# A change to a kernel

A Trainium2 kernel in raw Bass. Each change is traced through the code before it is run; then its result is given, and at the end why.

## The inputs

The reference program's inputs, by name, type and shape:

~~~text
x: float32 [1, 128, 256]
ctx_1024: float32 [1, 12544, 256]
mask_BxS2_ff1: float32 [1, 12544]
mask_BxSxS2_bk0: bool [1, 128, 12544]
L0_xattn_gamma_x: float32 [256]
L0_xattn_beta_x: float32 [256]
L0_xattn_gamma_l: float32 [256]
L0_xattn_beta_l: float32 [256]
L0_xattn_Wq: float32 [256, 512]
L0_xattn_Wkv: float32 [256, 1024]
L0_xattn_Wo: float32 [512, 256]
L0_attn_W_in: float32 [1024, 256]
L0_attn_conv_w: float32 [512, 1, 4]
L0_attn_conv_b: float32 [512]
L0_attn_A_log: float32 [512, 16]
L0_attn_D: float32 [512]
L0_attn_W_out: float32 [256, 512]
L0_ffn_shared_w1: float32 [256, 1024]
L0_ffn_shared_b1: float32 [1024]
L0_ffn_shared_w2: float32 [1024, 256]
L0_ffn_shared_b2: float32 [256]
L0_ffn_router_w: float32 [256, 8]
L0_ffn_router_b: float32 [8]
L0_ffn_exp_w1: float32 [8, 256, 1024]
L0_ffn_exp_b1: float32 [8, 1024]
L0_ffn_exp_w2: float32 [8, 1024, 256]
L0_ffn_exp_b2: float32 [8, 256]
L1_xattn_wq: float32 [256, 256]
L1_xattn_bq: float32 [256]
L1_xattn_wk: float32 [256, 256]
L1_xattn_bk: float32 [256]
L1_xattn_wv: float32 [256, 256]
L1_xattn_bv: float32 [256]
L1_attn_time_mix_k: float32 [1, 1, 256]
L1_attn_time_mix_v: float32 [1, 1, 256]
L1_attn_time_mix_r: float32 [1, 1, 256]
L1_attn_time_mix_g: float32 [1, 1, 256]
L1_attn_time_decay: float32 [16]
L1_attn_time_faaaa: float32 [16]
L1_attn_W_r: float32 [256, 256]
L1_attn_W_k: float32 [256, 256]
L1_attn_W_v: float32 [256, 256]
L1_attn_W_g: float32 [256, 256]
L1_attn_W_o: float32 [256, 256]
L1_attn_ln_w: float32 [256]
L1_attn_ln_b: float32 [256]
L1_ffn_W1: float32 [8, 256, 1024]
L1_ffn_b1: float32 [8, 1024]
L1_ffn_W2: float32 [8, 1024, 256]
L1_ffn_b2: float32 [8, 256]
L1_ffn_Wr: float32 [256, 8]
L1_ffn_br: float32 [8]
L2_xattn_ln_g: float32 [256]
L2_xattn_ln_b: float32 [256]
L2_xattn_w_in: float32 [1024, 256]
L2_xattn_wp_w1: float32 [128, 256]
L2_xattn_wp_b1: float32 [128]
L2_xattn_wp_ln_g: float32 [128]
L2_xattn_wp_ln_b: float32 [128]
L2_xattn_wp_w2: float32 [3, 128]
L2_xattn_wp_b2: float32 [3]
L2_xattn_w_out: float32 [256, 1024]
L2_xattn_b_out: float32 [256]
L2_attn_W_in: float32 [256, 1024]
L2_attn_W_conv: float32 [512, 1, 4]
L2_attn_b_conv: float32 [512]
L2_attn_W_xproj: float32 [512, 48]
L2_attn_W_dt: float32 [16, 512]
L2_attn_b_dt: float32 [512]
L2_attn_A_log: float32 [512, 16]
L2_attn_D: float32 [512]
L2_attn_W_out: float32 [512, 256]
L2_ffn_w1: float32 [256, 128]
L2_ffn_b1: float32 [128]
L2_ffn_w2: float32 [128, 8]
L2_ffn_b2: float32 [8]
L2_ffn_expert_W: float32 [8, 256, 256]
L2_ffn_expert_b: float32 [8, 256]
L3_attn_Wq: float32 [256, 256]
L3_attn_bq: float32 [256]
L3_attn_Wk: float32 [256, 256]
L3_attn_bk: float32 [256]
L3_attn_Wv: float32 [256, 256]
L3_attn_bv: float32 [256]
L3_ffn_W1: float32 [8, 256, 1024]
L3_ffn_b1: float32 [8, 1024]
L3_ffn_W2: float32 [8, 1024, 256]
L3_ffn_b2: float32 [8, 256]
~~~

## The kernel

This version passes the check below. Parts that the changes do not touch are left out, as marked.

~~~python
from contextlib import ExitStack
import numpy as np
import concourse.bass as bass
from concourse import mybir
P = 128
DIM = 256
DC = DIM // P
BANK = 512
EPS = 1e-5
ALU = mybir.AluOpType
ACT = mybir.ActivationFunctionType
AX = mybir.AxisListType
# ... lines 13 to 16 left out
TILES = 7
# ... lines 18 to 29 left out
class Stage:
# ... lines 31 to 36 left out
    def sb(self, name, shape, dt=F32):
        return self.memory.enter_context(self.nc.sbuf_tensor(f"{self.name}_{name}", shape, dt))
    def psum(self, name, banks=1):
        shape = [P, BANK] if banks == 1 else [P, banks, BANK]
        return self.memory.enter_context(self.nc.psum_tensor(f"{self.name}_{name}", shape, F32))
    def sem(self, name):
        if name not in self.sems:
            self.sems[name] = self.memory.enter_context(self.nc.semaphore(f"{self.name}_{name}"))
        return self.sems[name]
# ... lines 46 to 59 left out
    S.unstarted = []
def after(eng, sem, n):
    eng.wait_ge(sem, n + 1)
class Link:
    def __init__(self, eng, sem):
        self.eng, self.sem, self.n = eng, sem, 0
# ... lines 66 to 71 left out
        self.sem, self.total = sem, 0
# ... lines 73 to 75 left out
def run_ahead(eng, steps, first, both, second, started=False):
# ... lines 77 to 83 left out
def norm_vector(dve, link, S, tag, x, xn, w, rows=P):
# ... lines 85 to 92 left out
def norm_scalar(act, S, tag, w, rows=P):
    act.wait_ge(S.sem(tag + "_var"), 1)
    act.activation(w[:rows, 9:10], w[:rows, 8:9], ACT.Sqrt).then_inc(S.sem(tag + "_std"), 1)
def turn_tensor(pe, S, tag, xn, ps, ident, ready=None):
    pe.wait_ge(S.sem(ready or tag + "_xn"), 1)
    for c in range(DC):
        last = pe.transpose(ps[:, c * P:(c + 1) * P], xn[:, c * P:(c + 1) * P], ident[:, :])
# ... lines 100 to 124 left out
    act.activation(probs, probs, ACT.Exp, accum_out=w[:, 1:2]).then_inc(S.sem(tag + "_exp"), 1)
class ExpertWeights:
    def __init__(self, nc, name, pairs, depth=4, small=()):
        self.S, self.pairs, self.depth = Stage(nc, name + "w"), pairs, depth
        self.small, self.loads = {}, Loads(self.S.sem("small"))
        for key, shape, parts in small:
# ... lines 131 to 134 left out
        S, k = self.S, e % self.depth
# ... lines 136 to 143 left out
        for buffer, parts in self.small.values():
# ... lines 145 to 158 left out
        S, k, last = self.S, e % self.depth, None
# ... lines 160 to 168 left out
        S, last = self.S, None
# ... lines 170 to 175 left out
    def output(self, pe, e, hT, out, whole=True):
        S, k, last = self.S, e % self.depth, None
# ... lines 178 to 181 left out
        for f in range(8):
            last = pe.matmul(out, hT[:, f, :], self.w2[k][:, f, :], start=(whole and f == 0), stop=(whole and f == 7),
                             skip_group_check=not whole)
# ... lines 185 to 187 left out
        self.S = Stage(nc, name)
# ... lines 189 to 191 left out
        for buffer, pieces in self.buffers:
# ... lines 193 to 200 left out
def l3_attn(nc, A, R):
    H, HD = 16, 16
    R.experts = ExpertWeights(nc, "l3f", [(A["L3_ffn_W1"][e], A["L3_ffn_W2"][e]) for e in range(8)], small=[
        ("b1r", [64, P], [(slice(0, 64), A["L3_ffn_b1"].rearrange("e (f p) -> (e f) p", p=P))]),
        ("b2", [8, DIM], [(slice(0, 8), A["L3_ffn_b2"])])])
    with Stage(nc, "l3a") as S:
        w, bias = R.ahead.tensors()
# ... lines 208 to 210 left out
        pt, pqk, pv = S.psum("pt"), S.psum("pqk"), S.psum("pv")
# ... lines 212 to 229 left out
                dve.tensor_tensor(e[:, :], s[:, :], top[:, :], ALU.subtract).then_inc(S.sem("shifted"), 1)
# ... lines 231 to 241 left out
                act.wait_ge(S.sem("shifted"), 1)
# ... lines 243 to 263 left out
        steps = S.sb("steps", [P, 2, LIM])
# ... lines 265 to 269 left out
        pt, pm = S.psum("pt"), S.psum("pm")
        ph = [S.psum(f"ph{b}", 2) for b in range(2)]
        py = [S.psum(f"py{b}") for b in range(2)]
# ... lines 273 to 342 left out
class KeyStats:
# ... lines 344 to 347 left out
    def __init__(self, nc, S, A, R, mem, rows):
        def sb(name, shape, dt=F32):
            return mem.enter_context(nc.sbuf_tensor(f"{S.name}_stats_{name}", shape, dt))
        self.total, self.minus = [sb(n, [P, R.keys // P]) for n in ("total", "minus")]
        self.junk = [sb(f"junk{t}", [P, DIM]) for t in range(self.BY_SCALAR)]
        self.S, self.R, self.M = S, R, R.keys // CHUNK
# ... lines 354 to 361 left out
        self.bank = mem.enter_context(nc.psum_tensor(f"{S.name}_stats_bank", [P, BANK], F32))
    def sem(self, n):
        return self.S.sem("stats_" + n)
# ... lines 365 to 379 left out
    def squares_about_mean(self, act, m):
# ... lines 381 to 392 left out
        for t in range(self.BY_SCALAR):
            last = act.activation(self.junk[t][:, :], self.raw[b][:, t, :], ACT.Square,
                                  bias=self.minus[:, first + t:first + t + 1],
# ... lines 396 to 398 left out
        at = self.pieces[k]
        last = at.stop // TILES
# ... lines 401 to 414 left out
        at = self.pieces[k]
# ... lines 416 to 418 left out
        at = self.pieces[k]
# ... lines 420 to 422 left out
        at = self.pieces[k]
# ... lines 424 to 431 left out
        at = self.pieces[k]
# ... lines 433 to 437 left out
        self.S = S
# ... lines 439 to 443 left out
        self.rs = [S.sb(f"max_rs{b}", [P, MAX_CHUNK]) for b in range(2)]
        self.cs = [S.sb(f"max_cs{b}", [P, 2, MAX_CHUNK]) for b in range(2)]
    def sem(self, n):
        return self.S.counted("max_" + n)
# ... lines 448 to 456 left out
def rotated_keys(nc, S, A, R, qb, w_k, bias_k, other, top, chunks, seed, loads):
    nc = S.nc
    steps = R.keys // MAX_CHUNK // 2
    raw, rs, cs = loads.raw, loads.rs, loads.cs
# ... lines 461 to 463 left out
    HEADS = 4
    with ExitStack() as mem:
        def sb(name, shape, dt=F32):
            return mem.enter_context(nc.sbuf_tensor(f"{S.name}_max_{name}", shape, dt))
        def ps(name, banks=1):
            shape = [P, BANK] if banks == 1 else [P, banks, BANK]
            return mem.enter_context(nc.psum_tensor(f"{S.name}_max_{name}", shape, F32))
# ... lines 471 to 479 left out
        psc = ps("ps", HEADS)
        sem = lambda n: S.counted("max_" + n)
        number = lambda b, i: 2 * i + b
        with nc.Block() as block:
# ... lines 484 to 587 left out
            def _(act):
                def other_keys(b, i, c):
# ... lines 590 to 592 left out
                    act.activation(k1[b][:, c, :], p1[:, 0:MAX_CHUNK], ACT.Identity,
                                   bias=bias1[:, c:c + 1]).then_inc(sem("k1_read"), 1)
# ... lines 595 to 623 left out
            def _(pe):
                def project(out, w, b, cols, x):
# ... lines 626 to 629 left out
                def block_of_keys(b, i, p):
# ... lines 631 to 636 left out
                    project(pa[p], w_k, b, slice(p * P, (p + 1) * P), xin).then_inc(sem("a_proj"), 1)
                def other_keys(b, i, c):
# ... lines 639 to 641 left out
                    project(p1, w1, b, slice(c * P, (c + 1) * P), raw).then_inc(sem("k1_proj"), 1)
                def scores(b, i, p):
                    after(pe, sem(f"kb{b}"), 2 * i + p + 1)
                    after(pe, sem(f"copied{1 - p}"), 2 * number(b, i) + 2 * p)
                    for ab in range(2):
                        for hh in range(HEADS):
                            rows = slice(32 * hh, 32 * hh + 32)
                            last = pe.matmul(psc[:, hh, 0:MAX_CHUNK], qb[rows, 2 * ab + p, :], kb[b][rows, 2 * ab + p, :],
                                             start=(ab == 0), stop=(ab == 1))
                    last.then_inc(sem(f"scored{b}"), 1)
# ... lines 652 to 668 left out
            def _(pool):
# ... lines 670 to 675 left out
                def combine(b, i, p):
# ... lines 677 to 682 left out
                    pool.tensor_tensor(kf[b][:, p, :], terms[p][:, 0, :], terms[p][:, 1, :], ALU.subtract).then_inc(
                        sem(f"differences{p}"), 1)
                    pool.tensor_tensor(kf[b][:, 2 + p, :], terms[p][:, 2, :], terms[p][:, 3, :], ALU.add).then_inc(
                        sem(f"sums{p}"), 1)
# ... lines 687 to 701 left out
        g, ab, to = head_rows(n)
# ... lines 703 to 705 left out
        g, ab, to = head_rows(n)
# ... lines 707 to 714 left out
        self.S, self.rows, self.qT, self.copies = S, rows, qT, copies
# ... lines 716 to 740 left out
class KeyChunks:
    def __init__(self, nc, S, A, R, mem, heads, kc, kt_src, v_src, project, masks):
        def sb(name, shape, dt=F32):
            return mem.enter_context(nc.sbuf_tensor(f"{S.name}_att_{name}", shape, dt))
        self.S, self.masks, self.wide = S, masks, heads == 8
# ... lines 746 to 751 left out
        self.kt = [sb(f"kt{b}", [P, kc, CHUNK]) if self.wide else sb(f"kt{b}", [STACK + 3, 16, CHUNK], BF16)
                   for b in range(2)]
        self.kt_count = 16 * 4 if self.wide else 16 * len(PARTS_OF_K)
        self.vin = [sb(f"vin{b}", [P, DC, CHUNK] if project else [P, TILES, DIM]) for b in range(2)]
        if masks == "query_key":
            self.mq = [sb(f"mq{b}", [P, CHUNK], U8) for b in range(2)]
            self.mask_src = A["mask_qk"].rearrange("q (n k) -> n q k", k=CHUNK)
    def load(self, sp, b, i):
        sem = lambda n: self.S.counted("att_" + n)
        n = i * 2 + b
        if self.wide:
            heads_apart(sp, self.kt[b], self.kt_src[bass.ds(n, 1)].squeeze(0), sem(f"kt{b}"))
        else:
            parts_to_rows(sp, self.kt[b], self.kt_src[bass.ds(n, 1)].squeeze(0), PARTS_OF_K, sem(f"kt{b}"))
        sp.dma_start(self.vin[b][:, :, :], self.v_src[bass.ds(n, 1)].squeeze(0)).then_inc(sem(f"vin{b}"), 16)
        if self.masks == "query_key":
            sp.dma_start(self.mq[b][:, :], self.mask_src[bass.ds(n, 1)].squeeze(0)).then_inc(sem(f"mq{b}"), 16)
def attend(nc, S, R, heads, per_chunk, q, chunks, w_v, bias_v, top, masks, O, sums, last_tile=None, side=None):
    nc = S.nc
    wide = heads == 8
    vd = DIM // heads * (2 if wide else 1)
    steps = R.keys // CHUNK // 2
    octets = heads // 8
    mem = ExitStack()
    project = w_v is not None
    kt, vin, kt_count = chunks.kt, chunks.vin, chunks.kt_count
    with mem:
# ... lines 779 to 788 stand in the diff
            rs = sb("rs", [P, 2 * TILES])
        if masks == "query_key":
            mq = chunks.mq
# ... lines 792 to 798 stand in the diff
        pv = [mem.enter_context(nc.psum_tensor(f"{S.name}_att_pv{b}", [P, BANK], F32)) for b in range(2)]
        sem = lambda n: S.counted("att_" + n)
# ... lines 801 to 806 stand in the diff
        def tile_counts(i, t):
            return t % 2, i * vuses + t // 2
        def weighed(i, t, o):
            if wide or o:
                return sem(f"weighed{t % 2}"), i * vuses + t // 2
            return sem("weighed_first"), i * per_body + t
        def weighed_before(i, t, o):
            if wide or o == 0:
                return weighed(i, t, o)
            return sem(f"weighed{(t + 1) % 2}"), i * vuses + (t + 1) // 2
        with nc.Block() as block:
            @block.sync
            def _(sp):
                if not wide:
                    for b in range(2):
                        sp.dma_start(kt[b][STACK:STACK + 3, :, :], R.ones_row.unsqueeze(0).broadcast_to(
# ... lines 823 to 825 left out
                side.load(sp, 0)
                with sp.Fori(0, steps - 1) as i:
                    for b in range(2):
                        side.load(sp, 2 * i + b + 1)
                        done, n = weighed(i, TILES * (b + 1) - 1, octets - 1)
                        after(sp, done, n + 1)
                        if not project:
                            after(sp, sem(f"v_copied{b}"), i + 1)
                        if masks == "query_key":
                            after(sp, sem(f"mb{b}"), i + 1)
                        chunks.load(sp, b, i + 1)
                        side.spill(sp, i, b)
                for b in range(2):
                    if b == 0:
                        side.load(sp, 2 * (steps - 1) + b + 1)
                    side.spill(sp, steps - 1, b)
                side.finish(sp, steps)
            @block.vector
            def _(dve):
                if wide:
                    dve.tensor_copy(top_wide[:, :, :], top[:, :].unsqueeze(2).broadcast_to([P, heads, P])).then_inc(
                        S.sem("top_wide"), 1)
                dve.memset(zl[:, :], 0.0)
                if wide:
                    dve.memset(sums[:, :, :], 0.0)
                else:
                    for b in range(2):
                        dve.memset(v[b][:, :, vd:vd + 1], 1.0)
                dve.memset(zr[:, :], 0.0).then_inc(S.sem("constants"), 1)
                dve.wait_ge(S.sem("constants"), 1)
                if wide:
                    dve.wait_ge(S.sem("tops_made"), 1)
                    dve.tensor_copy(tops[:, :, :], psc[1][:, :, :].rearrange("p a (b q) -> p (a b) q", q=P)).then_inc(
                        S.sem("tops"), 1)
                    dve.wait_ge(S.sem("tops"), 1)
                else:
# ... lines 862 to 956 stand in the diff
                    shift.tensor(pe)
                if not wide:
                    pe.wait_ge(S.sem("ones_rows"), 32)
                def clear():
                    pe.wait_ge(S.sem("constants"), 1)
                    pe.matmul(O[:, :], zl[:, :], zr[:, :], start=True, stop=True)
                def values(i, t):
                    b, s = t // TILES, t % TILES
                    vb, j = tile_counts(i, t)
                    after(pe, sem(f"vin{b}"), (i + 1) * 16)
                    after(pe, sem(f"v{vb}"), j)
                    for d in range(DC):
                        last = pe.matmul(pv[vb][:, 0:heads * vd], vin[b][:, d, s * P:(s + 1) * P], w_v[:, d, :],
                                         start=(d == 0), stop=(d == DC - 1))
                    last.then_inc(sem(f"v_proj{vb}"), 1)
                def scores(i, t, o, keys=None):
                    b, s = t // TILES, t % TILES
                    u, j = octet_counts(i, t, o)
                    if o == 0 and s == 0 and keys is None:
                        after(pe, sem(f"kt{b}"), (i + 1) * kt_count)
                        if masks == "query_key":
                            after(pe, sem(f"mb{b}"), i + 1)
                    after(pe, sem(f"shifted{u}" if wide else f"probs{u}"), j)
                    if wide:
                        for c in range(4):
                            for g in range(2):
                                rows = slice(64 * g, 64 * g + 64)
                                lhs = kt[b][rows, c, s * P:(s + 1) * P] if keys is None else keys[rows, c, :]
                                last = pe.matmul(psc[u][:, g, c * P:(c + 1) * P], lhs, q[rows, c, :], start=(c == 0),
                                                 stop=(c == 3), skip_group_check=True)
                    for half in range(0 if wide else 2):
                        h0 = 8 * o + 4 * half
                        for k in range(4):
                            h = h0 + k
                            out = psc[u][:, half, k * P:(k + 1) * P]
                            if not wide:
                                last = pe.matmul(out, kt[b][:, h, s * P:(s + 1) * P], q.rows[:, h, :], start=(k == 0),
                                                 stop=(masks != "query_key" and k == 3), skip_group_check=True)
                        if masks == "query_key":
                            last = pe.matmul(psc[u][:, half, :].rearrange("p (k q) -> p k q", k=4),
                                             mb[b][:, s * P:(s + 1) * P],
                                             R.neg_big[:, :].unsqueeze(1).broadcast_to([P, 4, P]),
                                             start=False, stop=True, skip_group_check=True)
                    last.then_inc(sem(f"scores{u}"), 1)
                def weigh(i, t, o, vals=None):
                    u, j = octet_counts(i, t, o)
                    vb, jv = tile_counts(i, t)
# ... lines 1004 to 1010 stand in the diff
                            out = O[64 * (h % 2):64 * (h % 2) + vd, (h // 2) * P:(h // 2 + 1) * P]
                            lhs = vv[:, h, :]
# ... lines 1013 to 1019 stand in the diff
                    pe.wait_ge(S.sem("top_wide"), 1)
                    for h in range(heads):
                        last = pe.matmul(psc[1][:, h % 2, (h // 2) * P:(h // 2 + 1) * P], top_wide[:, h, :],
                                         R.ident[:, :], start=True, stop=True)
                    last.then_inc(S.sem("tops_made"), 1)
                else:
# ... lines 1026 to 1055 stand in the diff
            @block.gpsimd
            def _(pool):
                start_counts(pool, S)
SPLIT = CHUNK // 2
PAIRS = 2 * TILES
AHEAD_UNITS = 10
LATE_STEPS, EARLY_STEPS = (0, 0, 2, 2, 3, 3), (5, 5, 7, 7, 9, 9, 10, 10, 12, 12)
GAP_STEP, TOP_PAIR, SPLIT_STEP, FACTOR_PAIR = 4, 6, 7, 9
class SplitKeys:
    def __init__(self, nc, S, A, R, mem, src=None, halves=False, spare=None):
        def sb(name, shape, dt=F32):
            return mem.enter_context(nc.sbuf_tensor(f"{S.name}_side_{name}", shape, dt))
        self.S, self.per_chunk = S, 2 if halves else 1
        if spare is None:
            self.xin, self.rest = sb("xin", [P, DC, CHUNK]), sb("rest", [P, DC, CHUNK])
            self.kp = [sb(f"kp{b}", [P, 3, DC, CHUNK], BF16) for b in range(self.per_chunk)]
        else:
            self.xin, self.rest, part = spare.room_for_splitting()
            self.kp = [part]
        self.kf = self.xin
        self.src = (A["ctxT"].rearrange("(c p) k -> c p k", p=P) if src is None else src).rearrange(
            "c p (n k) -> n p c k", k=CHUNK)
        self.dst = R.KS.rearrange("c p (n k) -> n p c k", k=CHUNK)
    def sem(self, n):
        return self.S.counted("side_" + n)
    def load(self, sp, m):
        after(sp, self.sem("rest"), self.per_chunk * m)
        sp.sem_inc(self.S.sem("side_begun"), 1)
        sp.dma_start(self.xin[:, :, :], self.src[bass.ds(m, 1)].squeeze(0)).then_inc(self.sem("xin"), 16)
    def spill(self, sp, i, b):
# ... lines 1086 to 1088 left out
        sp.dma_start(self.dst[bass.ds(m, 1)].squeeze(0), self.parts(b).rearrange(
# ... lines 1090 to 1092 left out
    def high(self, act, i, b, c):
        m = 2 * i + b
        if c == 0:
            if len(self.kp) == 2:
                after(act, self.sem(f"spilled{b}"), i * 16)
            else:
                after(act, self.sem(f"spilled{1 - b}"), (i + b) * 16)
            after(act, self.sem("xin"), (m + 1) * 16)
        act.activation(self.parts(b)[:, 0, c, :], self.kf[:, c, :], ACT.Copy).then_inc(self.sem("high"), 1)
# ... lines 1102 to 1104 left out
    def middle_half(self, act, i, b, c):
        after(act, self.sem("rest"), 2 * (2 * i + b) + c + 1)
        act.activation(self.parts(b)[:, 1, c, :], self.rest[:, c, :], ACT.Copy).then_inc(self.sem("middle"), 1)
    def rest_half(self, dve, i, b, c):
        m = 2 * i + b
        after(dve, self.sem("high"), 2 * m + c + 1)
        after(dve, self.sem("low"), 2 * m)
        dve.tensor_tensor(self.rest[:, c, :], self.kf[:, c, :], self.parts(b)[:, 0, c, :], ALU.subtract).then_inc(
            self.sem("rest"), 1)
    def low_half(self, dve, i, b, c):
        after(dve, self.sem("middle"), 2 * (2 * i + b) + c + 1)
        parts = self.parts(b)
        dve.tensor_tensor(parts[:, 2, c, :], self.rest[:, c, :], parts[:, 1, c, :], ALU.subtract).then_inc(
            self.sem("low"), 1)
    def subtract(self, pool, i, b):
        m = 2 * i + b
        parts = self.parts(b)
        after(pool, self.sem("high"), (m + 1) * DC)
        after(pool, self.sem("low"), m)
        pool.tensor_tensor(self.rest[:, :, :], self.kf[:, :, :], parts[:, 0], ALU.subtract).then_inc(
            self.sem("rest"), 1)
        after(pool, self.sem("middle"), m + 1)
        pool.tensor_tensor(parts[:, 2], self.rest[:, :, :], parts[:, 1], ALU.subtract).then_inc(
            self.sem("low"), 1)
# ... lines 1129 to 1136 left out
        self.high = sb("first_high", [P, DC, CHUNK], BF16)
        self.vin, self.mrow = sb("first_vin", [P, DC * CHUNK]), sb("first_mrow", [P, CHUNK])
# ... lines 1139 to 1143 left out
class Heads16:
    def __init__(self, nc, S, A, R, masks):
        self.nc, self.S, self.A, self.R, self.keyed = nc, S, A, R, masks == "key"
        first = R.first
        self.high, self.kt = [first.high], [first.kt]
# ... lines 1149 to 1159 left out
    def allocate(self, mem, q_rows, proj):
        nc, S = self.nc, self.S
        def sb(name, shape, dt=F32):
            return mem.enter_context(nc.sbuf_tensor(f"{S.name}_{name}", shape, dt))
# ... lines 1164 to 1173 left out
        self.ring = [mem.enter_context(nc.psum_tensor(f"{S.name}_ring{u}", [P, BANK], F32)) for u in range(3)]
        self.pm = [mem.enter_context(nc.psum_tensor(f"{S.name}_pm{u}", [P, 2, BANK], F32)) for u in range(2)]
    def sem(self, n):
        return self.S.counted("fl_" + n)
    def load_high(self, sp, i, b):
        src, sem = self.high_src[bass.ds(i * 2 + b, 1)].squeeze(0), self.sem(f"high{b}")
        sp.dma_start(self.high[b][:, :, 0:SPLIT], src[:, :, 0:SPLIT]).then_inc(sem, 16)
        sp.dma_start(self.high[b][64:P, :, SPLIT:], src[0:64, :, SPLIT:]).then_inc(sem, 16)
        sp.dma_start(self.high[b][0:64, :, SPLIT:], src[64:P, :, SPLIT:]).then_inc(sem, 16)
    def load_values(self, sp, i, b):
        sp.dma_start(self.vin[b][:, :, :], self.v_src[bass.ds(i * 2 + b, 1)].squeeze(0)).then_inc(
            self.sem(f"vin{b}"), 16)
    def load_mask(self, sp, i, b):
# ... lines 1187 to 1189 left out
        else:
            sp.dma_start(self.mq[b][:, :], src).then_inc(self.sem(f"mq{b}"), 16)
# ... lines 1192 to 1204 left out
    def run(self, lead, q, qb, qb_turned, O, bias):
        nc, S, R, keyed, sem, q_rows = self.nc, self.S, self.R, self.keyed, self.sem, self.q_rows
        H = 16
        C = R.keys // CHUNK
        steps = C // 2
        units = 16
        high, vin, kt, mrow = self.high, self.vin, self.kt, self.mrow
# ... lines 1212 to 1216 left out
        def bodies(eng, body, unrolled=False):
# ... lines 1218 to 1243 left out
        taken, filled, weighed = [S.sem(f"fl_{n}") for n in ("taken", "filled", "weighed")]
# ... lines 1245 to 1249 left out
        with mem:
            def sb(name, shape, dt=F32):
                return mem.enter_context(nc.sbuf_tensor(f"{S.name}_{name}", shape, dt))
# ... lines 1253 to 1265 left out
            with nc.Block() as block:
                @block.sync
                def _(sp):
# ... lines 1269 to 1283 left out
                    def body(i, b):
                        m = 2 * i + b
                        i1, b1 = ahead(i, b, 1)
                        i2, b2 = ahead(i, b, 2)
                        if exists(i, b, 2):
                            after(sp, sem("max_read"), units * (m + 1))
                            sp.sem_inc(S.sem("high_begun"), 1)
                            self.load_high(sp, i2, b2)
                            self.load_mask(sp, i2, b2)
                        if exists(i, b, 1):
                            if keyed:
                                after(sp, filled, N * m + full.index(("values", TILES - 1)) + 1)
                            else:
                                after(sp, sem(f"v{b1}"), i1)
                            sp.sem_inc(S.sem("values_begun"), 1)
                            self.load_values(sp, i1, b1)
                            after(sp, weighed, PAIRS * m + 2)
                            sp.sem_inc(S.sem("stack_begun"), 1)
                            self.load_stack(sp, i1, b1)
                            top_to_rows(i1, b1)
                    bodies(sp, body)
                @block.vector
                def _(dve):
# ... lines 1307 to 1354 left out
                    def body(i, b):
                        m = 2 * i + b
                        i1, b1 = ahead(i, b, 1)
                        after(dve, weighed, PAIRS * m + 1)
                        after(dve, taken, N * m + full.index(("factors", 0)) + 1)
                        dve.tensor_tensor(O[:, :], O[:, :], F[:, :], ALU.mult).then_inc(sem("rescaled"), 1)
                        if not keyed and exists(i, b, 1):
                            mask_tiles(i1, b1)
                        for j in range(PAIRS):
                            if j == GAP_STEP and exists(i, b, 1):
                                after(dve, sem("max_read"), units * (m + 2))
                                dve.tensor_tensor(gap[:, :], top[b][:, :], top[b1][:, :], ALU.subtract).then_inc(
                                    sem("gap"), 1)
                            if j == GAP_STEP and not keyed and exists(i, b, 2):
                                mask_bias(*ahead(i, b, 2))
                            for unit in unit_list(i, b, j):
                                maximum(*unit)
                            if j == SPLIT_STEP and exists(i, b, 1):
                                at = full.index(("values", TOP_PAIR // 2 + 1) if keyed else ("top", 0))
                                split_top(i1, b1, N * (m + 1) + at + 1)
# ... lines 1375 to 1389 left out
                def _(act):
# ... lines 1391 to 1393 left out
                    def quad(i, b, n, at):
# ... lines 1395 to 1398 left out
                        into, scores = pt[n % 4][:, :, :], ring[at % 3][:, :].rearrange("p (k q) -> p k q", q=P)
                        if keyed:
                            act.sem_inc(S.sem("exps_begun"), 1)
                            ins = act.activation(into, scores, ACT.Exp,
                                                 bias=R.mask_col[:, bass.ds(m * TILES + n // 4, 1)])
                        else:
                            ins = act.activation(into, scores, ACT.Exp)
                        ins.then_inc(taken, 1)
                    def values(b, t, bank):
                        return act.activation(v[b][:, t, :, 0:16], bank[:, 0:DIM].rearrange("p (h d) -> p h d", h=H),
                                              ACT.Copy)
# ... lines 1410 to 1417 left out
                    def body(i, b):
                        m = 2 * i + b
                        i1, b1 = ahead(i, b, 1)
                        for at, (kind, n) in enumerate(full if exists(i, b, 1) else short):
                            if kind == "quad":
                                quad(i, b, n, at)
                            if kind == "quad" and n == 2 * FACTOR_PAIR - 3 and exists(i, b, 1):
                                after(act, sem("gap"), m + 1)
                                act.activation(fac[:, :, :], gap[:, :].unsqueeze(2).broadcast_to([P, H, 32]),
                                               ACT.Exp).then_inc(sem("fac"), 1)
                            if kind != "quad":
                                after(act, filled, N * (m + 1) + at + 1)
                            if kind == "values":
                                copied = values(b if n else b1, n, ring[at % 3])
                            has_top = exists(i, b, 1) and (kind == "top" or (kind == "values" and n == TOP_PAIR // 2 + 1))
                            if has_top:
                                after(act, sem("split"), m + 1)
                                top_rows(ring[at % 3])
                            elif kind == "values":
                                copied.then_inc(taken, 1)
                            if kind == "factors":
                                after(act, sem("rescaled"), m + 1)
                                act.activation(F[:, :], ring[at % 3][:, :], ACT.Copy).then_inc(taken, 1)
# ... lines 1441 to 1443 left out
                def _(pe):
# ... lines 1445 to 1478 left out
                    def quad(i, b, n, bank):
                        t = n // 4
                        for k in range(4):
                            h = 4 * (n % 4) + k
                            last = pe.matmul(bank[:, k * P:(k + 1) * P], kt[b][:, h, t * P:(t + 1) * P],
                                             q_rows[b][:, h, :], start=(k == 0), stop=(keyed and k == 3),
                                             skip_group_check=True)
# ... lines 1486 to 1518 left out
                    def weigh(i, b, j):
                        m = 2 * i + b
                        after(pe, taken, N * (m + 1) + place(i, b, ("quad", 2 * j + 1)) + 1)
                        if j == 0:
                            if not keyed:
                                after(pe, sem(f"v{b}"), i + 1)
                            after(pe, sem("rescaled"), m + 1)
                        for n in (2 * j, 2 * j + 1):
                            for k in range(4):
                                last = pe.matmul(O[32 * k:32 * k + 17, n % 4 * P:(n % 4 + 1) * P],
                                                 v[b][:, n // 4, 4 * (n % 4) + k, :], pt[n % 4][:, k, :], start=False,
                                                 stop=False, skip_group_check=True)
                        last.then_inc(weighed, 1)
# ... lines 1532 to 1549 left out
                    def body(i, b):
                        i1, b1 = ahead(i, b, 1)
                        for j in range(PAIRS):
                            if j + 1 < PAIRS:
                                group(i, b, j + 1)
                            elif exists(i, b, 1):
                                group(i1, b1, 0)
                            for unit in unit_list(i, b, j):
                                max_unit(*unit)
                            weigh(i, b, j)
# ... lines 1560 to 1565 left out
                def _(pool):
# ... lines 1567 to 1576 left out
                    if not keyed:
# ... lines 1578 to 1583 left out
                        def body(i, b):
                            if exists(i, b, 1):
                                after(pool, weighed, PAIRS * (2 * i + b) + 1)
                                copy_values(*ahead(i, b, 1))
                        bodies(pool, body)
def l3_xattn(nc, A, R):
    H = 16
    R.ahead = AheadWeights(nc, "l3aw", [
        ("w", [P, DC, 3 * DIM], [((slice(None), slice(None), slice(n * DIM, (n + 1) * DIM)), by_rows(A[f"L3_attn_{name}"]))
                                 for n, name in enumerate(("Wq", "Wk", "Wv"))]),
        ("bias", [P, 3 * DIM], [((slice(None), slice(n * DIM, (n + 1) * DIM)), A[f"L3_attn_{name}"].partition_broadcast(P))
                                for n, name in enumerate(("bq", "bk", "bv"))])])
    with R.heads_last.S as S:
# ... lines 1597 to 1600 left out
        R.ident16 = S.sb("ident16", [P, P], BF16)
# ... lines 1602 to 1604 left out
        with ExitStack() as keep:
            heads = R.heads_last
# ... lines 1607 to 1658 left out
def l1_xattn(nc, A, R):
    H = 16
    R.folded = FoldedKeys(nc, A, R.first.vin)
    R.early = DecayWeights(nc, A)
    with R.heads.S as S:
# ... lines 1664 to 1673 left out
        heads = R.heads
        heads.allocate(keep, q_rows, w[:, 1, :, :])
        q = QueryRows(nc, S, keep, q_rows, qT, DC)
        pt, pq, _ = heads.ring
# ... lines 1678 to 1722 left out
def l0_xattn(nc, A, R):
    H, HD, KC = 8, 64, 4
    INNER = H * HD
    R.ahead = AheadWeights(nc, "l0aw", [("w_in", [P, DC, 1024], [(slice(None), by_rows(A["L0_attn_W_in"]))])])
    with Stage(nc, "l0x") as S:
# ... lines 1728 to 1731 left out
        bias_k, bias_v = S.sb("bias_k", [P, KC]), S.sb("bias_v", [P, INNER])
# ... lines 1733 to 1737 left out
        with ExitStack() as mem:
            def sb(name, shape, dt=F32):
                return mem.enter_context(nc.sbuf_tensor(f"l0x_{name}", shape, dt))
# ... lines 1741 to 1746 left out
            pt, pq, pk, pv = [mem.enter_context(nc.psum_tensor(f"l0x_p{n}", [P, BANK], F32)) for n in range(4)]
# ... lines 1748 to 1901 left out
                    pool.wait_ge(S.sem("masks"), 32)
# ... lines 1903 to 1906 left out
        sums = S.sb("sums", [P, H, P])
        with ExitStack() as mem:
# ... lines 1909 to 1911 left out
            side = SplitKeys(nc, S, A, R, mem, R.K1, halves=True)
            attend(nc, S, R, H, 2, q, chunks, wv, bias_v, top, None, O, sums, last_tile=(kl, vl), side=side)
        with ExitStack() as mem:
            def sb(name, shape, dt=F32):
                return mem.enter_context(nc.sbuf_tensor(f"l0x_{name}", shape, dt))
# ... lines 1917 to 1957 left out
def l2_xattn(nc, A, R):
# ... lines 1959 to 1962 left out
    steps = R.keys // CHUNK // 2
    folded = R.folded
    w, bias = folded.w, folded.bias
    with Stage(nc, "l2x") as S:
# ... lines 1967 to 1982 left out
        with ExitStack() as mem:
            def sb(name, shape, dt=F32):
                return mem.enter_context(nc.sbuf_tensor(f"l2x_{name}", shape, dt))
# ... lines 1986 to 2004 left out
            heads = lambda ap: ap.rearrange("p a (b d) -> p (a b) d", d=P)
            src = A["ctxT"].rearrange("(c p) (n k) -> n p c k", p=P, k=CHUNK)
            rs = sb("rs", [P, 2 * TILES])
            side = SplitKeys(nc, S, A, R, mem, spare=R.first)
# ... lines 2009 to 2024 left out
            with nc.Block() as block:
# ... lines 2026 to 2083 left out
                        dve.tensor_copy(rs[:, :], R.rs[:, bass.ds(i * 2 * TILES, 2 * TILES)]).then_inc(S.counted("rs"), 1)
# ... lines 2085 to 2190 left out
                    dve.wait_ge(S.sem("shifted"), 1)
# ... lines 2192 to 2234 left out
                def _(pe):
                    def project(i, b, turn=False):
# ... lines 2237 to 2355 left out
                    pe.matmul(shift_out, cbT[:, :], rows[:, :], start=True, stop=True).then_inc(S.sem("shifted"), 1)
# ... lines 2357 to 2371 left out
        last = dve.tensor_scalar(xc[:, c, :], pad[:, c, 0:P], taps[:, c, 0:1], None, ALU.mult)
# ... lines 2373 to 2379 left out
        last = dve.tensor_scalar(xc[:, c, :], xc[:, c, :], bias[:, c:c + 1], None, ALU.add)
# ... lines 2381 to 2396 left out
def mamba(nc, A, R, name, weights, selective, experts=None):
    N3 = 16 + 2 * STATES
    with Stage(nc, name) as S:
# ... lines 2400 to 2418 left out
        pt, pi, pg, po = S.psum("pt"), S.psum("pi"), S.psum("pg"), S.psum("po")
        pd, py = S.psum("pd"), S.psum("py")
        loads = Loads(S.sem("loads"))
        with S.nc.Block() as block:
# ... lines 2423 to 2443 left out
            def _(dve):
# ... lines 2445 to 2468 left out
                wide = lambda ap: ap.unsqueeze(1).broadcast_to([P, STATES, P])
# ... lines 2470 to 2487 left out
                        dve.wait_ge(S.sem("summed"), c - 1)
# ... lines 2489 to 2500 left out
                dve.wait_ge(S.sem("summed"), IC)
                sums = py[:, :].rearrange("p (c t) -> p c t", c=IC)
# ... lines 2503 to 2560 left out
                    last.then_inc(S.sem("summed"), 1)
# ... lines 2562 to 2566 left out
    R.experts = ExpertWeights(nc, "l0f", [(A["L0_ffn_shared_w1"], A["L0_ffn_shared_w2"])] + [
        (A["L0_ffn_exp_w1"][e], A["L0_ffn_exp_w2"][e]) for e in range(8)], small=[
        ("b1r", [72, P], [(slice(0, 64), A["L0_ffn_exp_b1"].rearrange("e (f p) -> (e f) p", p=P)),
                          (slice(64, 72), A["L0_ffn_shared_b1"].rearrange("(f p) -> f p", p=P))]),
        ("b2", [8, DIM], [(slice(0, 8), A["L0_ffn_exp_b2"])]),
        ("b2s", [P, DIM], [(slice(0, P), A["L0_ffn_shared_b2"].partition_broadcast(P))]),
# ... lines 2573 to 2577 left out
    R.routed = RoutedWeights(nc, A)
    R.ahead = AheadWeights(nc, "l2aw", [("w_in", [P, DC, 1024], [(slice(None), by_rows(A["L2_attn_W_in"]))])])
# ... lines 2580 to 2584 left out
        self.S, self.A, self.H = Stage(nc, "l1a"), A, 16
        S = self.S
# ... lines 2587 to 2610 left out
        S = self.S
# ... lines 2612 to 2618 left out
        S = self.S
# ... lines 2620 to 2622 left out
        S, H = self.S, self.H
# ... lines 2624 to 2637 left out
    S = E.S
# ... lines 2639 to 2651 left out
        pt, prk, pvg, po = psum("pt"), psum("prk"), psum("pvg"), psum("po")
        pa = psum("pa", 4)
        R.experts = X = ExpertWeights(nc, "l1f", [(A["L1_ffn_W1"][e], A["L1_ffn_W2"][e]) for e in range(8)], small=[
            ("b1r", [64, P], [(slice(0, 64), A["L1_ffn_b1"].rearrange("e (f p) -> (e f) p", p=P))]),
            ("b2", [8, DIM], [(slice(0, 8), A["L1_ffn_b2"])]),
            ("wr", [P, DC, 8], [(slice(0, P), by_rows(A["L1_ffn_Wr"]))]),
            ("br", [P, 8], [(slice(0, P), A["L1_ffn_br"].partition_broadcast(P))])])
# ... lines 2659 to 3141 left out
        def sb(name, shape, dt=F32):
            return memory.enter_context(nc.sbuf_tensor(name, shape, dt))
# ... lines 3144 to 3202 left out
~~~

## The check

Each version is built for the chip and then run in the instruction-level simulator with its race detector on. The run must end, and the outputs must be finite and agree with the reference within bounds. A version can fail by a data race, a semaphore race, a deadlock, NaN or inf, wrong values, a read of memory that it has not written, or a refusal by the build. The simulator fills memory that was never written with NaN and refuses most reads of bytes that still belong to an earlier tile.

## Change 1, to the kernel above

~~~diff
--- before.py
+++ after.py
@@ -779,10 +779,10 @@
         def sb(name, shape, dt=F32):
             return mem.enter_context(nc.sbuf_tensor(f"{S.name}_att_{name}", shape, dt))
         if wide:
-            v = [sb(f"v{b}", [P, heads, vd]) for b in range(2)]
+            v = [sb(f"v{b}", [P, heads, vd]) for b in range(4)]
         else:
             v = [sb(f"v{b}", [P, heads, vd + 1]) for b in range(2)]
-        pt = [sb(f"pt{b}", [P, 8, P]) for b in range(2)]
+        pt = [sb(f"pt{b}", [P, 8, P]) for b in range(4)]
         zl, zr = sb("zl", [P, P]), sb("zr", [P, BANK])
         first_exp = sb("first_exp", [P, 1])
         if project:
@@ -792,7 +792,7 @@
             mb = [sb(f"mb{b}", [P, CHUNK], BF16) for b in range(2)]
         if wide:
             tops = sb("tops", [P, heads, P])
-            top_wide = sb("top_wide", [P, heads, P])
+            top_wide = pt[3]
         else:
             shift = TopRows(nc, S, mem, R, top, heads, q.rows[STACK:STACK + 3].rearrange("n h q -> n (h q)"))
         psc = [mem.enter_context(nc.psum_tensor(f"{S.name}_att_ps{b}", [P, 2, BANK], F32)) for b in range(2)]
@@ -801,6 +801,8 @@
         per_body = 2 * TILES
         uses = per_body * octets // 2
         vuses = per_body // 2
+        def buffer(i, t):
+            return (i * per_body + t) % 4
         def octet_counts(i, t, o):
             k = t * octets + o
             return k % 2, i * uses + k // 2
@@ -862,95 +864,77 @@
                     shift.vector(dve)
                 def subtract(i, t):
                     u, j = octet_counts(i, t, 0)
+                    at = buffer(i, t)
                     after(dve, sem(f"scores{u}"), j + 1)
-                    after(dve, *weighed(i, t, 0))
-                    after(dve, sem(f"summed{u}"), j)
-                    dve.tensor_tensor(pt[u][:, :, :], psc[u][:, :, :].rearrange("p a (b q) -> p (a b) q", q=P),
+                    if j >= 2:
+                        after(dve, sem(f"weighed{u}"), j - 1)
+                        after(dve, sem(f"summed{u}"), j - 1)
+                    dve.tensor_tensor(pt[at][:, :, :], psc[u][:, :, :].rearrange("p a (b q) -> p (a b) q", q=P),
                                       tops[:, :, :], ALU.subtract).then_inc(sem(f"shifted{u}"), 1)
                 def weights_sum(i, t):
                     u, j = octet_counts(i, t, 0)
                     after(dve, sem(f"probs{u}"), j + 1)
                     after(dve, sem(f"summed{1 - u}"), j + (1 if u else 0))
-                    dve.tensor_tensor(sums[:, :, :], sums[:, :, :], pt[u][:, :, :], ALU.add).then_inc(
+                    dve.tensor_tensor(sums[:, :, :], sums[:, :, :], pt[buffer(i, t)][:, :, :], ALU.add).then_inc(
                         sem(f"summed{u}"), 1)
                 def tile(i, t):
-                    b, s = t // TILES, t % TILES
                     vb, j = tile_counts(i, t)
-                    if masks == "query_key" and s == 0:
-                        after(dve, sem(f"mq{b}"), (i + 1) * 16)
-                        after(dve, sem(f"chunk_used{b}"), i)
-                        dve.tensor_scalar(mb[b][:, :], mq[b][:, :], -1.0, 1.0, ALU.mult, ALU.add).then_inc(
-                            sem(f"mb{b}"), 1)
-                    after(dve, sem(f"weighed{vb}"), j)
-                    if project:
-                        after(dve, sem(f"v_proj{vb}"), j + 1)
-                        dve.scalar_tensor_tensor(v[vb][:, :, 0:vd],
-                                                 pv[vb][:, 0:heads * vd].rearrange("p (h d) -> p h d", h=heads),
-                                                 rs[:, t:t + 1], bias_v[:, :].rearrange("p (h d) -> p h d", h=heads),
-                                                 ALU.mult, ALU.add).then_inc(sem(f"v{vb}"), 1)
-                    else:
-                        after(dve, sem(f"vin{b}"), (i + 1) * 16)
-                        dve.tensor_copy(v[vb][:, :, 0:vd],
-                                        vin[b][:, s, :].rearrange("p (h d) -> p h d", h=heads)).then_inc(
-                            sem(f"v{vb}"), 1)
-                        if s == TILES - 1:
-                            after(dve, sem(f"v{vb}"), j + 1)
-                            dve.sem_inc(sem(f"v_copied{b}"), 1)
-                with dve.Fori(0, steps) as i:
-                    if project:
-                        dve.sem_inc(S.sem("values_begun"), 1)
-                        dve.tensor_copy(rs[:, :], R.rs[:, bass.ds(i * per_body, per_body)]).then_inc(sem("rs"), 1)
-                        after(dve, sem("rs"), i + 1)
-                    for t in range(per_body):
-                        tile(i, t)
-                        if wide:
-                            subtract(i, t)
-                        if wide and t:
-                            weights_sum(i, t - 1)
-                        s = t % TILES
-                        if s in (3, 5):
-                            side.rest_half(dve, i, t // TILES, (s - 3) // 2)
-                        if s == 5:
-                            side.low_half(dve, i, t // TILES, 0)
-                        if t == TILES:
-                            side.low_half(dve, i, 0, 1)
-                    if wide:
-                        weights_sum(i, per_body - 1)
+                    if j >= 2:
+                        after(dve, sem(f"weighed{vb}"), j - 1)
+                    after(dve, sem(f"v_proj{vb}"), j + 1)
+                    dve.scalar_tensor_tensor(v[buffer(i, t)][:, :, :],
+                                             pv[vb][:, 0:heads * vd].rearrange("p (h d) -> p h d", h=heads),
+                                             rs[:, t:t + 1], bias_v[:, :].rearrange("p (h d) -> p h d", h=heads),
+                                             ALU.mult, ALU.add).then_inc(sem(f"v{vb}"), 1)
+                def beside(i, t):
+                    s = t % TILES
+                    if s in (3, 5):
+                        side.rest_half(dve, i, t // TILES, (s - 3) // 2)
+                    if s == 5:
+                        side.low_half(dve, i, t // TILES, 0)
+                    if t == TILES:
+                        side.low_half(dve, i, 0, 1)
+                for i in range(steps):
+                    dve.sem_inc(S.sem("values_begun"), 1)
+                    dve.tensor_copy(rs[:, :], R.rs[:, i * per_body:(i + 1) * per_body]).then_inc(sem("rs"), 1)
+                    after(dve, sem("rs"), i + 1)
+                    for t in range(0, per_body, 2):
+                        two = (t, t + 1)
+                        for n in two:
+                            subtract(i, n)
+                        for n in two:
+                            tile(i, n)
+                        for n in two:
+                            if n >= 2:
+                                weights_sum(i, n - 2)
+                            elif i:
+                                weights_sum(i - 1, per_body - 2 + n)
+                        for n in two:
+                            beside(i, n)
                     side.low_half(dve, i, 1, 1)
-                if last_tile:
-                    subtract(steps, 0)
-                    weights_sum(steps, 0)
+                for n in (per_body - 2, per_body - 1):
+                    weights_sum(steps - 1, n)
+                subtract(steps, 0)
+                weights_sum(steps, 0)
             @block.scalar
             def _(act):
-                def exps(i, t, o):
-                    u, j = octet_counts(i, t, o)
-                    if wide:
-                        after(act, sem(f"shifted{u}"), j + 1)
-                        act.activation(pt[u][:, :, :], pt[u][:, :, :], ACT.Exp).then_inc(sem(f"probs{u}"), 1)
-                        return
-                    after(act, sem(f"scores{u}"), j + 1)
-                    after(act, *weighed_before(i, t, o))
-                    if masks == "key":
-                        act.sem_inc(S.sem("exps_begun"), 1)
-                        tile_ap = R.mask_col[:, bass.ds(i * per_body + t, 1)]
-                        ins = act.activation(pt[u][:, :, :], psc[u][:, :, :].rearrange("p a (b q) -> p (a b) q", q=P),
-                                             ACT.Exp, bias=tile_ap)
-                    else:
-                        ins = act.activation(pt[u][:, :, :], psc[u][:, :, :].rearrange("p a (b q) -> p (a b) q", q=P),
-                                             ACT.Exp)
-                    ins.then_inc(sem(f"probs{u}"), 1)
+                def exps(i, t):
+                    u, j = octet_counts(i, t, 0)
+                    into = pt[buffer(i, t)]
+                    after(act, sem(f"shifted{u}"), j + 1)
+                    act.activation(into[:, :, :], into[:, :, :], ACT.Exp).then_inc(sem(f"probs{u}"), 1)
                 act.activation(first_exp[:, :], R.ident[:, 0:1], ACT.Exp)
-                with act.Fori(0, steps) as i:
-                    for t in range(per_body):
-                        for o in range(octets):
-                            exps(i, t, o)
-                        s = t % TILES
-                        if s in (2, 4):
-                            side.high(act, i, t // TILES, s // 2 - 1)
-                        if s in (4, 6):
-                            side.middle_half(act, i, t // TILES, s // 2 - 2)
-                if last_tile:
-                    exps(steps, 0, 0)
+                for i in range(steps):
+                    for t in range(0, per_body, 2):
+                        exps(i, t)
+                        exps(i, t + 1)
+                        for n in (t, t + 1):
+                            s = n % TILES
+                            if s in (2, 4):
+                                side.high(act, i, n // TILES, s // 2 - 1)
+                            if s in (4, 6):
+                                side.middle_half(act, i, n // TILES, s // 2 - 2)
+                exps(steps, 0)
             @block.tensor
             def _(pe):
                 if not wide:
@@ -1004,7 +988,7 @@
                     after(pe, sem(f"probs{u}"), j + 1)
                     if vals is None:
                         after(pe, sem(f"v{vb}"), jv + 1)
-                    vv = v[vb] if vals is None else vals
+                    vv = v[buffer(i, t)] if vals is None else vals
                     for k in range(8):
                         h = 8 * o + k
                         if wide:
@@ -1013,7 +997,7 @@
                         else:
                             out = O[32 * (h % 4):32 * (h % 4) + vd + 1, (h // 4) * P:(h // 4 + 1) * P]
                             lhs = vv[:, h, :]
-                        last = pe.matmul(out, lhs, pt[u][:, h // 2 + 4 * (h % 2) if wide else k, :], start=False, stop=False, skip_group_check=True)
+                        last = pe.matmul(out, lhs, pt[buffer(i, t)][:, h // 2 + 4 * (h % 2), :], start=False, stop=False, skip_group_check=True)
                     done, n = weighed(i, t, o)
                     last.then_inc(done, 1)
                 if wide:
@@ -1026,30 +1010,25 @@
                     shift.wait(pe)
                     q.wait(pe)
                 order = [(t, o) for t in range(per_body) for o in range(octets)]
-                def start(i, t, o, last_body):
-                    scores(i, t, o)
-                    if project and o == 0:
-                        if t + 1 < per_body:
-                            values(i, t + 1)
-                        elif not last_body:
-                            values(i + 1, 0)
-                def body(i, last_body):
-                    for n, (t, o) in enumerate(order):
-                        if n + 1 < len(order):
-                            start(i, *order[n + 1], last_body)
-                        elif not last_body:
-                            start(i + 1, *order[0], False)
-                        weigh(i, t, o)
-                if project:
-                    values(0, 0)
-                start(0, 0, 0, steps == 1)
+                def begin(i, t):
+                    for n in (t, t + 1):
+                        scores(i, n, 0)
+                    for n in (t, t + 1):
+                        values(i, n)
+                scores(0, 0, 0)
+                values(0, 0)
+                values(0, 1)
                 clear()
-                if wide:
-                    pe.wait_ge(S.sem("tops"), 1)
-                if steps > 1:
-                    with pe.Fori(0, steps - 1) as i:
-                        body(i, False)
-                body(steps - 1, True)
+                pe.wait_ge(S.sem("tops"), 1)
+                scores(0, 1, 0)
+                for i in range(steps):
+                    for t in range(0, per_body, 2):
+                        if t + 2 < per_body:
+                            begin(i, t + 2)
+                        elif i + 1 < steps:
+                            begin(i + 1, 0)
+                        for n in (t, t + 1):
+                            weigh(i, n, 0)
                 if last_tile:
                     scores(steps, 0, 0, keys=last_tile[0])
                     weigh(steps, 0, 0, vals=last_tile[1])
~~~

### Trace

1. Hunks, in order.
 - Lines 779-798: wide `v` goes from 2 to 4 buffers, `pt` from 2 to 4, and `top_wide = pt[3]`.
 - Line 801: `buffer(i, t) = (i*14+t) % 4`.
 - DVE: `subtract`, `weights_sum` and `tile` use `buffer`; waits on `weighed` and `summed` become `j - 1` under `j >= 2`; tiles run in pairs; sums trail by a pair; `Fori` becomes a Python loop; query_key and unprojected branches go.
 - ACT: `exps` and `side` calls run in pairs, unrolled.
 - PE: `weigh` reads `v[buffer]` and `pt[buffer]`; the order becomes `begin` (two scores, two values), then two weighs.
 - SP is unchanged and keeps its `Fori`.

2. Numbers. The printed call passes `H = 8`, masks `None`, `wv` and a `last_tile`. So `wide` and `project` hold, `per_body` = 14, `octets` = 1, `uses` = `vuses` = 7. With g = 14i+t, parity u = g%2 (14 is even) and j = g//2. Both `octet_counts` and `tile_counts` give these. `after(s, n)` waits for n+1, and `start_counts` gives each counted semaphore its first 1.

3. Are four buffers covered by the looser waits? Tile g writes `pt[g%4]`, last used by g-4, which has index j-2 in its parity. `after(dve, sem(f"weighed{u}"), j - 1)` needs j-1 weighs of that parity, indices 0..j-2.
 - g=4: j=2, one weigh, tile 0. g=17 (i=1,t=3): j=8, seven weighs, the last index 6, tile 13 = 17-4.
 - `summed{u}` with `j - 1` covers the sum's read of the same tile. ACT's in-place exp precedes the weigh through `probs`.
 - `tile` has the same wait for `v[g%4]`. Tiles 0..3 have no earlier user except `pt[3]`.

4. Is `pt[3]` overwritten while it is `top_wide`? The shapes agree, [P,8,P]. DVE writes it, and PE reads it after `pe.wait_ge(S.sem("top_wide"), 1)`. DVE then passes `dve.wait_ge(S.sem("tops_made"), 1)` before any `subtract`. Tile 3's write therefore follows PE's last read.

5. PSUM. `psc` takes 4 banks, `pv` 2, `O` 1. `psc[1]` holds the tops first: `scores(0, 1, 0)` stands after `pe.wait_ge(S.sem("tops"), 1)`, while `scores(0,0,0)` writes `psc[0]`. Later scores wait for `shifted{u}` at j, the subtract of g-2 that emptied the banks. `values(i,t)` waits for `v{vb}` at j, so DVE has left `pv[vb]`. `clear` precedes the first `weigh`. No two engines meet in a bank.

6. PE/DVE/ACT progress.
 - First pair: PE issues scores 0, values 0 and 1, clear, scores 1, then `begin(0,2)`. DVE runs subtract 0,1 and tile 0,1 with no dependence on `begin`, which releases scores 2,3 and values 2,3. ACT exps 0,1 release weigh 0,1.
 - Pair t=4: subtract 4 needs weigh 0 and sum 0. Weigh 0 is issued before `begin(0,4)`; sum 0 ran in DVE's pair 2. Both are behind.
 - Pair t=12, i: PE issues `begin(i+1,0)`, needing `shifted` of 12 and 13 and `v` of 12 and 13; DVE's pair 12 supplies them from scores and values issued earlier. `kt0` and `vin0` of i+1 are loaded after weigh 6, also earlier.

7. Chunk reloads. SP waits for weigh of t=6 (weighed0 index 7i+3) before reloading buffer 0. All scores and values reading buffer 0 are issued before weigh 6, and the Trainium skill states MATMULs complete in program order. t=13 covers buffer 1 likewise. `begin(i,6)` needs `kt1`, reloaded after weigh (i-1,13), which is behind. No circle here.

8. Side work in pairs: can ACT and DVE wait on each other?
 - ACT: high c0 after exps 3, high c1 and middle c0 after exps 5, middle c1 after exps 7. DVE: rest c0 in pair 2, rest c1 and low c0 in pair 4, low c1 in pair 6.
 - In pair 4 ACT does high c1 then middle c0, which needs rest c0 from pair 2. DVE's rest c1 needs high c1. Middle c1 in pair 6 needs rest c1 from pair 4.
 - b=1: high c0 in ACT pair 8, high c1 and middle c0 in pair 10, middle c1 in pair 12. DVE has rest c0 in 10, rest c1 and low c0 in 12, low c1 after the loop body. Each input is earlier or from the other engine's already reachable point.
 - `side.load(sp, 2*i+1)` waits only for pair 4's rest, so xin arrives for pair 8. Spill's first lines are left out, but low's order is unchanged.

9. Sums and tail. The sum order is g: pair 0 of body i>0 takes tiles 12,13 of i-1. The last body adds `weights_sum(steps - 1, 12)` and 13, then subtract and sum of tile (steps,0). For that tile j=7·steps and the buffer is 14·steps%4, the same in ACT and `weigh`. `summed1` at j needs tile 14·steps-1, just issued.

10. `rs` is rewritten at each body start. Does tile 13 still read it? Sum 11 waits for sum 10, issued after tile 13, and ACT/DVE queues are strict FIFO, so tile 13 is behind. `after(dve, sem("rs"), i + 1)` covers the new read.

11. Start counts: in `subtract` and `tile` the early `after(..., 0)` waits on `weighed` and `summed` are gone. Could an increment precede pool's 1?
 - `summed0`: the wait in sum 1 is for 2, and DVE cannot add a second before it passes. Both increments are needed, so the wait is unambiguous.
 - `weighed0`: SP names it first in build order, before `shifted`, and PE's first `scores` waits for `shifted0` to be 1. `start_counts` itself is left out, so pool's order is not visible. A count lacking the initial 1 can only delay DVE.

12. Space grows by 4 KiB (`v`) plus 8 KiB (`pt`) minus 4 KiB (`top_wide`): 8 KiB a partition. The stage's total cannot be formed from the printed lines. The non-wide path is now broken (`v` has two buffers there), but no printed call uses it.

13. Weighing: no printed line yields a fault. The riskiest access is tile 3's write to `pt[3]`, closed by the `tops_made` wait; next is the reuse at g-4, closed by `j - 1`. What stays open is the unseen SBUF total and pool's starting order. The forecast is a pass.

Verdict before the run: it passes the check (chance of passing: 77 in 100).

### Result

The version failed with a semaphore race.

~~~text
SemaphoreRace: Activation (I-2600) increments semaphore 207:l0x_att_probs0 from 2 to 3 and is not ordered after PE (I-2973)'s wait for it >= 2, which can be met by Pool (I-5225) (incremented it to 1) and also by this update: on hardware the wait may pass after either.
~~~

## Trying a fix

Activation's update of `probs0` from 2 to 3 is the exp of tile 2. PE's wait for 2 is weigh 0: it counts Pool's start and exp 0. Exp 2 follows exp 0 on ACT, but nothing puts it after Pool's start, so exps 0 and 2 could meet the wait with Pool late. Formerly `subtract` of tile 2 waited for weigh 0. Change 1 put that wait under `if j >= 2:`, and `weights_sum(0, 0)` now stands after `subtract(0, 2)`. Exp 3 exposes `probs1` alike. Step 11 weighed `summed0` and `weighed0`, not this pair. One cure is to have the exps follow Pool's starts. A DVE wait before `subtract(0, 0)` supplies that through `shifted`, and likewise covers `weighed0` and `weighed1`, whose cover otherwise likely rests on Pool's unseen order.

~~~diff
--- before.py
+++ after.py
@@ -895,4 +895,7 @@
                     if t == TILES:
                         side.low_half(dve, i, 0, 1)
+                for u in range(2):
+                    after(dve, sem(f"weighed{u}"), 0)
+                    after(dve, sem(f"probs{u}"), 0)
                 for i in range(steps):
                     dve.sem_inc(S.sem("values_begun"), 1)
~~~

Each added wait asks for 1, which only Pool can supply: every exp and weigh needs a later `subtract`. All ACT and PE increments of the four semaphores therefore follow Pool's starts, and the four-buffer schedule stays. No count or buffer size changes. `start_counts` is Pool's first call, so no circle is expected. The remaining risk is another fault hidden by this one, in the side work or the unrolled bodies; the printed `shifted`, `scores`, `v` and side chains appear ordered. Chance of passing: 80 in 100.

The patched version passed the check.

The pass bears out that putting the starting counts before the exps is enough; an order of exp 2 after weigh 0's wait would also have met the rule. The patch cures the fault for the check by a real order: DVE's first subtract also waits for Pool, while four buffers and paired tiles stay. The `weighed` waits guard a case that rests on `start_counts`, left out above; no run tested them alone, so their need is unproven. The patched version was not run on a chip.

## Why change 1 failed

The rule behind the message is this: an increment that a wait did not count, and that could meet it in place of one that it counted, must be ordered after that wait, or after the increments that it counted. Before the change, the subtract's wait for the weigh two tiles back gave the first of these orders. The wait of `weights_sum(0, 0)` for `probs0`, which then stood before subtract 2, gave the second.

The Trainium skill calls ScalarE's queue strict FIFO and says that engine-attached increments fire on completion, so on a chip a late Pool count only delays PE.

On a chip. Only the checker objects to this; by the code and the pages no harm to the result on a chip follows (not run).

The trace in hindsight. Step 11 went wrong. It asked "could an increment precede pool's 1?" but tested only `summed0` and `weighed0`, not the other counted semaphores. It also described the removed waits as "the early `after(..., 0)` waits"; the guard `if j >= 2:` removes the j = 1 waits too. The one on `weighed0` was a protection, as was the sum of tile 0 that stood before subtract 2.

Its test for `summed0`, that no second increment can come before the wait passes, was a right test. Applied to `probs0` it fails: subtract 2 needs `scores0` but no weigh and no sum, and exp 2 needs that subtract.

The remark that a missing 1 "can only delay DVE" judged harm to data, whereas the check also fails a wait that different increments can meet.

Step 3's reuse count for `pt` stands: j - 1 weighs cover the tile four earlier. It shows the buffers safe, not the semaphore order. Step 13's "no printed line yields a fault" is false. Its forecast left open Pool's starting order, but not whether ACT's increments follow Pool's start at all.

To carry over. When more buffers loosen a reuse wait in a kernel whose semaphores get a starting count from another engine, check for each counted semaphore whether its next increment can now precede an earlier wait. If it can, order that increment after the wait again, or after every increment that the wait counted, the starting count among them.
